# Window flush moved to the head of each window, ring announcements folded into the slot branch, and the attention step reordered across VectorE and TensorE with the spread maxima in another PSUM bank

A Trainium2 kernel in raw Bass, reviewed for correctness before it was run.

## The reference

~~~python
import numpy as np
import jax
import jax.numpy as jnp
def _softmax(x, axis=-1):
    return jax.nn.softmax(x, axis=axis)
def _gelu(x):
    return jax.nn.gelu(x, approximate=True)
def _silu(x):
    return jax.nn.silu(x)
def _sigmoid(x):
    return jax.nn.sigmoid(x)
def _layernorm(x, axis=-1, eps=1e-05):
    m = jnp.mean(x, axis=axis, keepdims=True)
    v = jnp.var(x, axis=axis, keepdims=True)
    return (x - m) / jnp.sqrt(v + eps)
def _scatter_add(tgt, idx, src, axis=0):
    return tgt.at[idx].add(src)
def _segment_sum(src, seg, n):
    return jax.ops.segment_sum(src, seg, n)
kernel_name = 'mk_gnn_resnorm_d2_gnn_r8_72dfe0'
def setup_inputs(seed: int=0):
    np.random.seed(seed)
    _w = jnp.asarray
    def _rec_inputs():
        import jax
        import jax.numpy as jnp
        _gk = jax.random.key(seed)
        x = -0.000202 + 1 * jax.random.normal(jax.random.fold_in(_gk, 1), (6250, 128), jnp.float32)
        src = jax.random.randint(jax.random.fold_in(_gk, 2), (100000,), 0, 6250, jnp.int32)
        dst = jnp.minimum((6250 * jax.random.uniform(jax.random.fold_in(_gk, 3), (100000,)) ** 2.0).astype(jnp.int32), 49999)
        _o = jnp.argsort(dst, stable=True)
        src = src[_o]
        dst = dst[_o]
        edge_attr_128 = -6.47781e-05 + 0.999943 * jax.random.normal(jax.random.fold_in(_gk, 11), (100000, 128), jnp.float32)
        edge_weight = 0.000614103 + 0.999867 * jax.random.normal(jax.random.fold_in(_gk, 13), (100000,), jnp.float32)
        return (x, src, dst, edge_attr_128, edge_weight)
    x, src, dst, edge_attr_128, edge_weight = _rec_inputs()
    def _L0_gnn_setup():
        import jax, jax.numpy as jnp
        import numpy as np
        N_NODES = 6250
        key = jax.random.key(seed)
        ks = jax.random.split(key, 8)
        x = jax.random.normal(ks[0], (N_NODES, 128), dtype=jnp.float32)
        edge_attr = jax.random.normal(ks[1], (200000, 128), dtype=jnp.float32)
        u = jax.random.normal(ks[2], (1, 16), dtype=jnp.float32)
        d_in = 128 + 128 + 16
        W1 = jax.random.normal(ks[3], (d_in, 1024), dtype=jnp.float32) * (1.0 / np.sqrt(d_in))
        b1 = jnp.zeros((1024,), dtype=jnp.float32)
        W2 = jax.random.normal(ks[4], (1024, 128), dtype=jnp.float32) * (1.0 / np.sqrt(1024))
        b2 = jnp.zeros((128,), dtype=jnp.float32)
        edge_index = jax.random.randint(ks[5], (2, 200000), 0, N_NODES, dtype=jnp.int64)
        return {'x': x, 'edge_attr': edge_attr, 'u': u, 'W1': W1, 'b1': b1, 'W2': W2, 'b2': b2, 'edge_index': edge_index}
    _L0_gnn_all = _L0_gnn_setup()
    _L0_gnn_in = {k: v for k, v in _L0_gnn_all.items() if k in ('u', 'W1', 'b1', 'W2', 'b2')}
    del _L0_gnn_all
    def _L1_gnn_setup():
        import jax, jax.numpy as jnp
        import numpy as np
        N, F, H, C = (6250, 128, 4, 32)
        E = 100000
        D = H * C
        def _tconv(x, src, dst, ea, Wq, bq, Wk, bk, Wv, bv, We, Ws, bs):
            n = x.shape[0]
            q = (x @ Wq + bq).reshape(n, H, C)
            k = (x @ Wk + bk).reshape(n, H, C)
            v = (x @ Wv + bv).reshape(n, H, C)
            e = (ea @ We).reshape(-1, H, C)
            kj = k[src] + e
            alpha = jnp.einsum('ehc,ehc->eh', q[dst], kj) / jnp.sqrt(jnp.float32(C))
            amax = jax.ops.segment_max(alpha, dst, num_segments=n)
            ex = jnp.exp(alpha - amax[dst])
            denom = jax.ops.segment_sum(ex, dst, num_segments=n)
            w = ex / (denom[dst] + 1e-16)
            msg = (v[src] + e) * w[:, :, None]
            out = jax.ops.segment_sum(msg, dst, num_segments=n).reshape(n, D)
            return out + x @ Ws + bs
        key = jax.random.key(seed)
        ks = jax.random.split(key, 24)
        s = lambda i, shape, scale: jax.random.normal(ks[i], shape, dtype=jnp.float32) * scale
        inp = {'x': s(0, (N, F), 1.0), 'edge_index': jax.random.randint(ks[1], (2, E), 0, N), 'edge_attr': s(2, (E,), 1.0), 'Wq1': s(3, (F, D), 1.0 / np.sqrt(F)), 'bq1': jnp.zeros((D,), jnp.float32), 'Wk1': s(4, (F, D), 1.0 / np.sqrt(F)), 'bk1': jnp.zeros((D,), jnp.float32), 'Wv1': s(5, (F, D), 1.0 / np.sqrt(F)), 'bv1': jnp.zeros((D,), jnp.float32), 'We1': s(6, (1, D), 1.0), 'Ws1': s(7, (F, D), 1.0 / np.sqrt(F)), 'bs1': jnp.zeros((D,), jnp.float32), 'Wq2': s(8, (D, D), 1.0 / np.sqrt(D)), 'bq2': jnp.zeros((D,), jnp.float32), 'Wk2': s(9, (D, D), 1.0 / np.sqrt(D)), 'bk2': jnp.zeros((D,), jnp.float32), 'Wv2': s(10, (D, D), 1.0 / np.sqrt(D)), 'bv2': jnp.zeros((D,), jnp.float32), 'We2': s(11, (1, D), 1.0), 'Ws2': s(12, (D, D), 1.0 / np.sqrt(D)), 'bs2': jnp.zeros((D,), jnp.float32)}
        return inp
    _L1_gnn_all = _L1_gnn_setup()
    _L1_gnn_in = {k: v for k, v in _L1_gnn_all.items() if k in ('Wq1', 'bq1', 'Wk1', 'bk1', 'Wv1', 'bv1', 'We1', 'Ws1', 'bs1', 'Wq2', 'bq2', 'Wk2', 'bk2', 'Wv2', 'bv2', 'We2', 'Ws2', 'bs2')}
    del _L1_gnn_all
    return {'x': x, 'src': src, 'dst': dst, 'edge_attr_128': edge_attr_128, 'edge_weight': edge_weight, 'L0_gnn_u': _L0_gnn_in['u'], 'L0_gnn_W1': _L0_gnn_in['W1'], 'L0_gnn_b1': _L0_gnn_in['b1'], 'L0_gnn_W2': _L0_gnn_in['W2'], 'L0_gnn_b2': _L0_gnn_in['b2'], 'L1_gnn_Wq1': _L1_gnn_in['Wq1'], 'L1_gnn_bq1': _L1_gnn_in['bq1'], 'L1_gnn_Wk1': _L1_gnn_in['Wk1'], 'L1_gnn_bk1': _L1_gnn_in['bk1'], 'L1_gnn_Wv1': _L1_gnn_in['Wv1'], 'L1_gnn_bv1': _L1_gnn_in['bv1'], 'L1_gnn_We1': _L1_gnn_in['We1'], 'L1_gnn_Ws1': _L1_gnn_in['Ws1'], 'L1_gnn_bs1': _L1_gnn_in['bs1'], 'L1_gnn_Wq2': _L1_gnn_in['Wq2'], 'L1_gnn_bq2': _L1_gnn_in['bq2'], 'L1_gnn_Wk2': _L1_gnn_in['Wk2'], 'L1_gnn_bk2': _L1_gnn_in['bk2'], 'L1_gnn_Wv2': _L1_gnn_in['Wv2'], 'L1_gnn_bv2': _L1_gnn_in['bv2'], 'L1_gnn_We2': _L1_gnn_in['We2'], 'L1_gnn_Ws2': _L1_gnn_in['Ws2'], 'L1_gnn_bs2': _L1_gnn_in['bs2']}
def reference(x, src, dst, edge_attr_128, edge_weight, L0_gnn_u, L0_gnn_W1, L0_gnn_b1, L0_gnn_W2, L0_gnn_b2, L1_gnn_Wq1, L1_gnn_bq1, L1_gnn_Wk1, L1_gnn_bk1, L1_gnn_Wv1, L1_gnn_bv1, L1_gnn_We1, L1_gnn_Ws1, L1_gnn_bs1, L1_gnn_Wq2, L1_gnn_bq2, L1_gnn_Wk2, L1_gnn_bk2, L1_gnn_Wv2, L1_gnn_bv2, L1_gnn_We2, L1_gnn_Ws2, L1_gnn_bs2):
    import jax
    import jax.numpy as jnp
    def _L0_gnn_ref(x, edge_attr, u, W1, b1, W2, b2, edge_index):
        import jax, jax.numpy as jnp
        import numpy as np
        N_NODES = 6250
        n = x.shape[0]
        recv_idx = edge_index[1]
        recv_agg = jax.ops.segment_sum(edge_attr, recv_idx, num_segments=n)
        u_b = jnp.broadcast_to(u, (n, u.shape[-1]))
        collected = jnp.concatenate([recv_agg, x, u_b], axis=-1)
        h = jax.nn.relu(collected @ W1 + b1)
        updated_nodes = h @ W2 + b2
        return updated_nodes
    def _L1_gnn_ref(x, edge_index, edge_attr, Wq1, bq1, Wk1, bk1, Wv1, bv1, We1, Ws1, bs1, Wq2, bq2, Wk2, bk2, Wv2, bv2, We2, Ws2, bs2):
        import jax, jax.numpy as jnp
        import numpy as np
        N, F, H, C = (6250, 128, 4, 32)
        E = 100000
        D = H * C
        def _tconv(x, src, dst, ea, Wq, bq, Wk, bk, Wv, bv, We, Ws, bs):
            n = x.shape[0]
            q = (x @ Wq + bq).reshape(n, H, C)
            k = (x @ Wk + bk).reshape(n, H, C)
            v = (x @ Wv + bv).reshape(n, H, C)
            e = (ea @ We).reshape(-1, H, C)
            kj = k[src] + e
            alpha = jnp.einsum('ehc,ehc->eh', q[dst], kj) / jnp.sqrt(jnp.float32(C))
            amax = jax.ops.segment_max(alpha, dst, num_segments=n)
            ex = jnp.exp(alpha - amax[dst])
            denom = jax.ops.segment_sum(ex, dst, num_segments=n)
            w = ex / (denom[dst] + 1e-16)
            msg = (v[src] + e) * w[:, :, None]
            out = jax.ops.segment_sum(msg, dst, num_segments=n).reshape(n, D)
            return out + x @ Ws + bs
        src, dst = (edge_index[0], edge_index[1])
        ea = edge_attr.reshape(-1, 1)
        h = _tconv(x, src, dst, ea, Wq1, bq1, Wk1, bk1, Wv1, bv1, We1, Ws1, bs1)
        h = jax.nn.relu(h)
        h = _tconv(h, src, dst, ea, Wq2, bq2, Wk2, bk2, Wv2, bv2, We2, Ws2, bs2)
        return jax.nn.relu(h)
    edge_index = jnp.stack([src, dst])
    x = _layernorm(x + _L0_gnn_ref(x, edge_attr_128, L0_gnn_u, L0_gnn_W1, L0_gnn_b1, L0_gnn_W2, L0_gnn_b2, edge_index), axis=-1)
    x = _layernorm(x + _L1_gnn_ref(x, edge_index, edge_weight, L1_gnn_Wq1, L1_gnn_bq1, L1_gnn_Wk1, L1_gnn_bk1, L1_gnn_Wv1, L1_gnn_bv1, L1_gnn_We1, L1_gnn_Ws1, L1_gnn_bs1, L1_gnn_Wq2, L1_gnn_bq2, L1_gnn_Wk2, L1_gnn_bk2, L1_gnn_Wv2, L1_gnn_bv2, L1_gnn_We2, L1_gnn_Ws2, L1_gnn_bs2), axis=-1)
    return x
_drawn_inputs = setup_inputs
def setup_inputs(seed=0):
    import zlib
    import numpy as np
    out = dict(_drawn_inputs(seed))
    spreads = {'L0_gnn_b1': (0.0, 0.1),
     'L0_gnn_b2': (0.0, 0.1),
     'L1_gnn_bq1': (0.0, 0.335),
     'L1_gnn_bk1': (0.0, 0.8),
     'L1_gnn_bv1': (0.0, 0.1),
     'L1_gnn_bs1': (0.0, 0.1),
     'L1_gnn_bq2': (0.0, 0.1),
     'L1_gnn_bk2': (0.0, 0.8),
     'L1_gnn_bv2': (0.0, 0.1),
     'L1_gnn_bs2': (0.0, 0.1)}
    factors = {}
    for name, (base, spread) in spreads.items():
        noise = np.random.default_rng([zlib.crc32(name.encode()), seed]).standard_normal(out[name].shape)
        drawn = base * np.exp(spread * noise) if base else spread * noise
        out[name] = jnp.asarray(drawn.astype(out[name].dtype))
    for name, factor in factors.items():
        out[name] = (out[name] * factor).astype(out[name].dtype)
    return out
~~~

## The kernel before

This version passed the check below.

Parts that the change does not touch are left out, as marked.

~~~python
from contextlib import ExitStack
import concourse.bass as bass
import concourse.mybir as mybir
import numpy as np
F32 = mybir.dt.float32
BF16 = mybir.dt.bfloat16
I32 = mybir.dt.int32
ALU = mybir.AluOpType
ACT = mybir.ActivationFunctionType
AX = mybir.AxisListType
P = 128
NODES, EDGES, FEAT, HEADS = 6250, 100000, 128, 4
HC = FEAT // HEADS
GLOB, HID = 16, 1024
NW = -(-NODES // P)
ROWS = NW * P
NT = -(-EDGES // P)
BODY = 4
HALF = BODY // 2
MIN_BODIES = 2
TABLE = NT + MIN_BODIES * BODY + 2
TB = -(-NT // P)
NCH = HID // P
SLOTS = 4
QW = FEAT + HEADS
HP = HC + 2
PW = HEADS * HP
OUTW = 7
OUT_OF = (-(-OUTW // 2), OUTW // 2)
BIG = float(2 ** 100)
SCALE = float(HC) ** -0.5
EPS = 1e-5
PACK = 1024
SUM_OF_COUNTS = "the bounds stage makes them so"
MAXB = NW * (-(-(NT + 1) // BODY)) + NW * MIN_BODIES
def repeat(ap, axis, n):
    shape = list(ap.shape)
    shape[axis] = n
    return ap.broadcast_to(shape)
def build(nc, x, x_t, src_t, dst_t, dst_r, ew_t, edge_attr, u_t, w1, b1_t, w2, b2,
          wcat1, bcat1, we1, wcat2, bcat2, we2, out):
    kv = [nc.dram_tensor(f"kv{n}", [ROWS, 2 * FEAT], F32).ap() for n in (1, 2)]
    ctx = ExitStack()
    with ctx:
        def sb(name, shape, dt=F32):
            return ctx.enter_context(nc.sbuf_tensor(name, shape, dt))
        def pb(name, shape, dt=F32):
            return ctx.enter_context(nc.psum_tensor(name, shape, dt))
        def sem(name):
            return ctx.enter_context(nc.semaphore(name))
# ... lines 51 to 58 left out
        identb = sb("identb", [P, P], BF16)
        ones = sb("ones", [P, P])
        sel = sb("sel", [P, 2 * HEADS, P], BF16)
        q_all = sb("q_all", [P, NW + 1, QW])
        s_all = sb("s_all", [P, NW + 1, FEAT])
        x1 = sb("x1", [P, NW, FEAT])
        acc_all = sb("acc_all", [P, NW, PW])
        agg_all = acc_all[:, :, 0:FEAT]
        wcat = [sb(f"wcat{n}", [P, 4 * FEAT]) for n in (0, 1)]
        bcat = [sb(f"bcat{n}", [P, 4 * FEAT]) for n in (0, 1)]
        web = [sb(f"web{n}", [P, FEAT]) for n in (0, 1)]
        zerob = sb("zerob", [P, P], BF16)
        ring = sb("ring", [P, SLOTS, BODY, 2 * FEAT])
        epst = sb("epst", [P, 1])
        stats_done = sem("stats_done")
        bank = [pb(f"bank{n}", [P, 512]) for n in range(8)]
        def tile_of(i, w_row, eng):
            first_body, first_tile = w_row
            return nc.s_assert_within(
                first_tile + (i - first_body) * BODY, 0, TABLE - BODY,
                skip_runtime_bounds_check_because="the bodies of a window end at most two bodies past its last tile")
        def window(eng, w):
            return unpack(eng, 0, w)
        def after(eng, w):
            return unpack(eng, 1, w)
        def unpack(eng, row, w):
            both = eng.value_load(tab[0:1, row, bass.ds(w, 1)], min_val=0, max_val=PACK * MAXB + NT)
            a = nc.s_assert_within(eng.snap(both // PACK), 0, MAXB, skip_runtime_bounds_check_because=SUM_OF_COUNTS)
# ... lines 87 to 95 left out
def bounds_stage(nc, ctx, m):
# ... lines 97 to 101 left out
    FAR = 1024.0
    with ExitStack() as c:
        def sb(name, shape, dt=F32):
            return c.enter_context(nc.sbuf_tensor(name, shape, dt))
# ... lines 106 to 121 left out
        loaded = c.enter_context(nc.semaphore("b_loaded"))
        made = c.enter_context(nc.semaphore("b_made"))
        steps = c.enter_context(nc.semaphore("b_steps"))
        turned = c.enter_context(nc.semaphore("b_turned"))
# ... lines 126 to 149 left out
        def _(sp):
# ... lines 151 to 158 left out
            for n, (wc, bc, we) in enumerate((("wcat1", "bcat1", "we1"), ("wcat2", "bcat2", "we2"))):
                sp.dma_start(wcat[n][:, :], m[wc]).then_inc(loaded, 16)
                sp.dma_start(bcat[n][:, :], repeat(m[bc], 0, P)).then_inc(loaded, 16)
                sp.dma_start(web[n][:, :], repeat(m[we], 0, P)).then_inc(loaded, 16)
            sp.wait_ge(loaded, 16 * 11)
        @block.vector
# ... lines 165 to 213 left out
        def _(pe):
# ... lines 215 to 219 left out
            pe.matmul(bank[1][0:1, 0:2 * W1], reach_c[:, :], ident[0:2 * W1, 0:2 * W1],
                      start=True, stop=True).then_inc(turned, 1)
def branch4(eng, i, emit):
    k = eng.snap(i % SLOTS)
    with eng.If(k < 2):
# ... lines 225 to 229 left out
        with eng.If(k < 3):
            emit(2)
        with eng.Else():
            emit(3)
def fill_ring(eng, m, windows, lag, start, landed, per_body, ready):
    window, tile_of = m["window"], m["tile_of"]
    def tell(at):
        def wait(k):
            eng.wait_ge(landed[k], (at // SLOTS) * per_body)
            eng.sem_inc(ready, 1)
        branch4(eng, at, wait)
    def one(i, row):
        t = eng.snap(tile_of(i, row, eng))
        branch4(eng, i, lambda k: start(k, i, t))
        tell(i + SLOTS - lag)
    with eng.Fori(0, windows) as w:
        a, t0 = window(eng, w)
        b, t1 = window(eng, w + 1)
        with eng.Fori(a, b) as i:
            one(i, (a, t0))
    total, first_tile = window(eng, windows)
    return total, first_tile, one, tell
def in_halves(eng, m, first, step, end):
    window = m["window"]
    first((0, 0, (0, window(eng, 0)[1])))
    with eng.Fori(0, NW) as w:
        a, t0 = window(eng, w)
        last, t1 = m["after"](eng, w)
        b = last + 1
        row = (a, t0)
        with eng.Fori(a, last) as i:
            step(0, (i, w, row), (i, w, row), (i + 1, w, row))
            step(1, (i, w, row), (i + 1, w, row), (i + 1, w, row))
        i = last
        ahead = (b, w + 1, (b, t1))
        step(0, (i, w, row), (i, w, row), ahead)
        step(1, (i, w, row), ahead, ahead)
        end(w, 2 * b)
def make_onehot(dve, m, out, s, now):
    i, w, row = now
    t = m["tile_of"](i, row, dve)
    return dve.scalar_tensor_tensor(
        out[:, :, :], repeat(m["iota_n"][:, :].unsqueeze(1), 1, HALF), m["wbase"][:, bass.ds(w, 1)],
        repeat(m["dst_sb"][:, bass.ds(t + HALF * s, HALF)].unsqueeze(2), 2, P), ALU.add, ALU.is_equal)
def collect_stage(nc, m):
    agg_all, ring, bank = (m[k] for k in ("agg_all", "ring", "bank"))
    edge_rows = m["edge_attr"].rearrange("(t p) f -> p t f", p=P)
    LAG = 2
    with ExitStack() as c:
        onehot = [c.enter_context(nc.sbuf_tensor(f"c_onehot{s}", [P, HALF, P], F32)) for s in (0, 1)]
        landed = [c.enter_context(nc.semaphore(f"c_landed{k}")) for k in range(SLOTS)]
        rows_ready, freed, hot, summed, closed, kept = (
            c.enter_context(nc.semaphore(n)) for n in
# ... lines 283 to 285 left out
        def _(sp):
            def load(k, i, t):
                sp.wait_ge(freed, i + 1)
                sp.dma_start(ring[:, k, :, 0:FEAT], edge_rows[:, bass.ds(t, BODY), :]).then_inc(landed[k], 16)
            sp.sem_inc(freed, SLOTS)
            total, _, _, tell = fill_ring(sp, m, NW, LAG, load, landed, 16, rows_ready)
# ... lines 292 to 294 left out
        def _(dve):
            def first(now):
                for s in (0, 1):
                    make_onehot(dve, m, onehot[s], s, now).then_inc(hot, 1)
            def step(s, now, near, far):
                dve.wait_ge(summed, 2 * now[0] + s + 1)
                make_onehot(dve, m, onehot[s], s, far).then_inc(hot, 1)
                if s == 1:
                    dve.sem_inc(freed, 1)
            def end(w, halves):
                dve.wait_ge(closed, w + 1)
                dve.tensor_copy(agg_all[:, bass.ds(w, 1), :].rearrange("p a f -> p (a f)"),
                                bank[0][:, 0:FEAT]).then_inc(kept, 1)
            in_halves(dve, m, first, step, end)
        @block.tensor
        def _(pe):
            def zero(start):
                return pe.matmul(bank[0][:, 0:FEAT], m["zerob"][:, :], m["zerob"][:, :], start=start, stop=not start,
                                 skip_group_check=True)
            with pe.Fori(0, NW) as w:
                a, _ = m["window"](pe, w)
                b, _ = m["window"](pe, w + 1)
                pe.wait_ge(kept, w)
                zero(True)
                with pe.Fori(a, b) as i:
                    for s in (0, 1):
                        if s == 0:
                            pe.wait_ge(rows_ready, i + 1 + LAG)
                        pe.wait_ge(hot, 2 * i + s + 1)
                        for k in range(HALF):
                            rows = ring[:, bass.ds(i % SLOTS, 1), HALF * s + k, 0:FEAT].rearrange("p a f -> p (a f)")
                            last = pe.matmul(bank[0][:, 0:FEAT], onehot[s][:, k, :], rows,
                                             start=False, stop=False, skip_group_check=True)
                        last.then_inc(summed, 1)
                zero(False).then_inc(closed, 1)
def store_projections(dve, chain, m, layer, w, proj, kv_out, prod):
    q_all, s_all, bcat, web = m["q_all"], m["s_all"], m["bcat"][layer], m["web"][layer]
    here = bass.ds(w, 1)
    chain(dve.tensor_tensor(kv_out[:, :], proj[:, FEAT:3 * FEAT], bcat[:, FEAT:3 * FEAT], ALU.add))
    chain(dve.scalar_tensor_tensor(q_all[:, here, 0:FEAT].rearrange("p a f -> p (a f)"), proj[:, 0:FEAT], SCALE,
                                   bcat[:, 0:FEAT], ALU.mult, ALU.add), wait=True)
    chain(dve.tensor_tensor(s_all[:, here, :].rearrange("p a f -> p (a f)"), proj[:, 3 * FEAT:4 * FEAT],
                            bcat[:, 3 * FEAT:4 * FEAT], ALU.add))
    chain(dve.tensor_tensor(prod, q_all[:, here, 0:FEAT].rearrange("p a f -> p (a f)"), web[:, :], ALU.mult), wait=True)
    chain(dve.tensor_reduce(q_all[:, here, FEAT:QW].rearrange("p a h -> p (a h)"),
                            prod.rearrange("p (h c) -> p h c", h=HEADS), AX.X, ALU.add), wait=True)
class Chain:
    def __init__(self, eng, sem, per, turn):
        self.eng, self.sem, self.base, self.n, self.per = eng, sem, turn * per, 0, per
    def __call__(self, ins, wait=False):
        ins.then_inc(self.sem, 1)
        self.n += 1
        if wait:
            self.eng.wait_ge(self.sem, self.base + self.n)
def update_stage(nc, m):
    agg_all, x1, bank, ident = (m[k] for k in ("agg_all", "x1", "bank", "ident"))
    with ExitStack() as c:
        def sb(name, shape, dt=F32):
            return c.enter_context(nc.sbuf_tensor(name, shape, dt))
# ... lines 354 to 375 left out
        (loaded, xt0, xt1, bias_ps, bias, aggw, aggt_ps, aggt, hid_ps, hid, y_ps, steps, stdev, xst_ps, xst, proj_ps,
         kept, stored) = (c.enter_context(nc.semaphore(n)) for n in names)
# ... lines 378 to 380 left out
        PER = 11
        NORMED, KV_DONE = 6, 7
        @block.sync
        def _(sp):
# ... lines 385 to 390 left out
            def load_xt(k, w):
                sp.dma_start(x_tw[:, k, :], m["x_t"][:, bass.ds(w * P, P)]).then_inc(xt_landed[k], 16)
            def store_kv(w):
                sp.wait_ge(steps, PER * w + KV_DONE)
                sp.dma_start(m["kv"][0][bass.ds(w * P, P), :], kv_out[:, :]).then_inc(stored, 16)
            load_xt(0, 0)
            with sp.Fori(0, NW // 2) as pair:
# ... lines 398 to 444 left out
        def _(act):
# ... lines 446 to 460 left out
            def norm(w):
                act.wait_ge(steps, PER * w + 4)
                act.activation(std[:, :], mv[:, 1:2], ACT.Sqrt, bias=m["epst"][:, :]).then_inc(stdev, 1)
                act.wait_ge(steps, PER * w + NORMED)
                act.activation(x1[:, bass.ds(w, 1), :].rearrange("p a f -> p (a f)"), xs[:, :], ACT.Copy).then_inc(kept, 1)
                act.wait_ge(xst_ps, w + 1)
                act.activation(xs_t[:, :], bank[4][:, 0:P], ACT.Copy).then_inc(xst, 1)
# ... lines 468 to 477 left out
        def _(dve):
            dve.wait_ge(loaded, 16 * 8)
            with dve.Fori(0, NW) as w:
                chain = Chain(dve, steps, PER, w)
                xw = x1[:, bass.ds(w, 1), :].rearrange("p a f -> p (a f)")
                dve.wait_ge(y_ps, w + 1)
                chain(dve.tensor_tensor(res[:, :], bank[3][:, 0:FEAT], b2b[:, :], ALU.add), wait=True)
                chain(dve.tensor_tensor(res[:, :], res[:, :], xw, ALU.add), wait=True)
                chain(dve.bn_stats(stats[:, :], res[:, :]), wait=True)
                dve.sem_inc(stats_done, 1)
                chain(dve.bn_aggr(mv[:, :], stats[:, :]), wait=True)
                dve.wait_ge(stdev, w + 1)
                chain(dve.reciprocal(std[:, :], std[:, :]), wait=True)
                chain(dve.tensor_scalar(xs[:, :], res[:, :], mv[:, 0:1], std[:, 0:1], ALU.subtract, ALU.mult))
                dve.wait_ge(proj_ps, w + 1)
                dve.wait_ge(stored, 16 * w)
                store_projections(dve, chain, m, 0, w, bank[5], kv_out, prod[:, :])
def attend_stage(nc, m, layer):
# ... lines 496 to 498 left out
    LAG = 1
    CREDIT = 2 * SLOTS - 2
    with ExitStack() as c:
        def sb(name, shape, dt=F32):
            return c.enter_context(nc.sbuf_tensor(f"a{layer}_{name}", shape, dt))
# ... lines 504 to 521 left out
        landed = [c.enter_context(nc.semaphore(f"a{layer}_landed{k}")) for k in range(SLOTS)]
        (rows_ready, idx_there, begun, filled, hot, hotted, turned_ps, turned, masked, narrowed, q_ps, prodded, dotted,
         ewq_there, scored, score_ps, score_tr, spread, maxed, new_max, falls, decayed, max_ps, shifts, weighed,
         valued, edged, summed, shrunk, added, flushed, reset) = (
            c.enter_context(nc.semaphore(f"a{layer}_{n}")) for n in (
                "rows_ready", "idx_there", "begun", "filled", "hot", "hotted", "turned_ps", "turned", "masked", "narrowed", "q_ps",
                "prodded", "dotted", "ewq_there", "scored", "score_ps", "score_tr", "spread", "maxed", "new_max",
                "falls", "decayed", "max_ps", "shifts", "weighed", "valued", "edged", "summed", "shrunk", "added",
                "flushed", "reset"))
        block = c.enter_context(nc.Block())
        def q_bank(s):
            return bank[2 + s][:, 0:HALF * QW].rearrange("p (t q) -> p t q", t=HALF)
        def max_bank(s):
            return bank[4][:, 2 * P + s * HALF * HEADS:2 * P + (s + 1) * HALF * HEADS]
        @block.gpsimd
        def _(pool):
            def gather(k, i, t):
                pool.wait_ge(valued, 2 * i)
                pool.tensor_copy(idx[:, k, :], src_sb[:, bass.ds(t, BODY)]).then_inc(idx_there, 1)
                pool.wait_ge(idx_there, i + 1)
                pool.sem_inc(begun, 1)
                for n in range(BODY):
                    pool.indirect_dma_start(
                        out=ring[:, k, n, :], out_offset=None, in_=kv_rows[:, :],
                        in_offset=bass.IndirectOffsetOnAxis(ap=idx[:, k, n:n + 1], axis=0)).then_inc(landed[k], 16)
            total, first_tile, one, tell = fill_ring(pool, m, NW, LAG, gather, landed, 16 * BODY, rows_ready)
            one(total, (total, first_tile))
            tell(total + SLOTS)
        @block.vector
        def _(dve):
            def products(s, near):
                i = near[0]
                nth = 2 * i + s + 1
                dve.wait_ge(q_ps, nth)
                if s == 0:
                    dve.wait_ge(rows_ready, i + 1 + LAG)
                dve.tensor_tensor(prod[:, :, :], q_bank(s)[:, :, 0:FEAT],
                                  ring[:, bass.ds(i % SLOTS, 1), HALF * s:HALF * (s + 1), 0:FEAT]
                                  .rearrange("p a t f -> p (a t) f"), ALU.mult).then_inc(prodded, 1)
                dve.wait_ge(prodded, nth)
                dve.tensor_reduce(dots[:, :, :].rearrange("p t h -> p (t h)"),
                                  prod[:, :, :].rearrange("p t (h c) -> p (t h) c", h=HEADS), AX.X,
                                  ALU.add).then_inc(dotted, 1)
                t = m["tile_of"](i, near[2], dve)
                dve.tensor_tensor(ewq[:, :, :], q_bank(s)[:, :, FEAT:QW],
                                  repeat(ew_sb[:, bass.ds(t + HALF * s, HALF)].unsqueeze(2), 2, HEADS),
                                  ALU.mult).then_inc(ewq_there, 1)
            def scores(s, near):
                nth = 2 * near[0] + s + 1
                dve.wait_ge(ewq_there, nth)
                dve.wait_ge(dotted, nth)
                dve.tensor_tensor(score[s][:, 0:HALF * HEADS], dots[:, :, :].rearrange("p t h -> p (t h)"),
                                  ewq[:, :, :].rearrange("p t h -> p (t h)"), ALU.add).then_inc(scored, 1)
            def first(now):
                for buf, value in ((score[0][:, :], 0.0), (score[1][:, :], 0.0), (acc[:, :, :], 0.0),
                                   (bank[7][:, 0:PW], 0.0), (maxes[0][:, 0, :], -2 * BIG)):
                    dve.memset(buf, value).then_inc(filled, 1)
                dve.wait_ge(filled, 5)
                dve.sem_inc(valued, CREDIT)
                for s in (0, 1):
                    make_onehot(dve, m, hotb[s], s, now).then_inc(hot, 1)
                products(0, now)
                scores(0, now)
            def step(s, now, near, far):
                i, w, row = now
                g = 2 * i + s
                products(1 - s, near)
                dve.wait_ge(hotted, g + 1)
                make_onehot(dve, m, hotb[s], s, far).then_inc(hot, 1)
                scores(1 - s, near)
                for k in range(HALF):
                    dve.wait_ge(spread, HALF * g + k + 1)
                    dve.tensor_reduce(maxes[s][:, 1 + k, :],
                                      bank[5 + k][:, :].rearrange("p (h e) -> p h e", h=HEADS), AX.X,
                                      ALU.max).then_inc(maxed, 1)
                dve.wait_ge(maxed, HALF * g + HALF)
                dve.wait_ge(reset, w)
                dve.tensor_reduce(maxes[1 - s][:, 0, :], maxes[s][:, :, :].rearrange("p k h -> p h k"), AX.X,
                                  ALU.max).then_inc(new_max, 1)
                dve.wait_ge(new_max, g + 1)
                dve.tensor_tensor(fall[:, :], maxes[s][:, 0, :], maxes[1 - s][:, 0, :],
                                  ALU.subtract).then_inc(falls, 1)
                dve.wait_ge(summed, g)
                dve.wait_ge(shrunk, g)
                dve.tensor_tensor(acc[:, :, :].rearrange("p h c -> p (h c)"),
                                  acc[:, :, :].rearrange("p h c -> p (h c)"), bank[7][:, 0:PW],
                                  ALU.add).then_inc(added, 1)
                dve.wait_ge(max_ps, g + 1)
                dve.tensor_tensor(shifted[:, :, :].rearrange("p t h -> p (t h)"), score[s][:, 0:HALF * HEADS],
                                  max_bank(s), ALU.subtract).then_inc(shifts, 1)
                dve.wait_ge(decayed, g + 1)
                dve.wait_ge(added, g + 1)
                dve.tensor_tensor(acc[:, :, :], acc[:, :, :], repeat(decay[:, :].unsqueeze(2), 2, HP),
                                  ALU.mult).then_inc(shrunk, 1)
                dve.wait_ge(weighed, g + 1)
                weight = pay[s][:, :, :, HC:HC + 1]
                t = m["tile_of"](i, row, dve)
                dve.tensor_tensor(pay[s][:, :, :, HC + 1:HP].rearrange("p t h a -> p t (h a)"),
                                  weight.rearrange("p t h a -> p t (h a)"),
                                  repeat(ew_sb[:, bass.ds(t + HALF * s, HALF)].unsqueeze(2), 2, HEADS),
                                  ALU.mult).then_inc(edged, 1)
                v = ring[:, bass.ds(i % SLOTS, 1), HALF * s:HALF * (s + 1), FEAT:2 * FEAT]
                dve.tensor_tensor(pay[s][:, :, :, 0:HC], v.rearrange("p a t (h c) -> p (a t) h c", h=HEADS),
                                  repeat(weight, 3, HC), ALU.mult).then_inc(valued, 1)
            def end(w, halves):
                dve.memset(maxes[0][:, 0, :], -2 * BIG).then_inc(reset, 1)
                dve.wait_ge(summed, halves)
                dve.wait_ge(shrunk, halves)
                dve.tensor_tensor(acc_all[:, bass.ds(w, 1), :].rearrange("p a c -> p (a c)"),
                                  acc[:, :, :].rearrange("p h c -> p (h c)"), bank[7][:, 0:PW],
                                  ALU.add).then_inc(flushed, 1)
            in_halves(dve, m, first, step, end)
        @block.tensor
        def _(pe):
            def turn(s, nth):
                pe.wait_ge(hot, nth)
                for k in range(HALF):
                    last = pe.matmul(bank[s][:, k * P:(k + 1) * P], hotb[s][:, k, :], identb[:, :], start=True, stop=True)
                last.then_inc(turned_ps, 1)
            def fetch_q(s, nth, w):
                pe.wait_ge(turned, nth)
                q = q_all[:, bass.ds(w, 1), :].rearrange("p a q -> p (a q)")
                for k in range(HALF):
                    last = pe.matmul(q_bank(s)[:, k, :], hot_t[s][:, k, :], q, start=True, stop=True)
                last.then_inc(q_ps, 1)
            def turn_scores(s, nth):
                pe.wait_ge(scored, nth)
                pe.transpose(bank[4][:, s * P:(s + 1) * P], score[s][:, :], ident[:, :]).then_inc(score_ps, 1)
            def spread_scores(s, nth):
                pe.wait_ge(masked, nth)
                pe.wait_ge(score_tr, nth)
                for k in range(HALF):
                    pe.matmul(bank[5 + k][:, :], identb[:, :], repeat(mask[s][:, k, :].unsqueeze(1), 1, HEADS),
                              start=True, stop=False)
                    for h in range(HEADS):
                        last = pe.matmul(bank[5 + k][:, h * P:(h + 1) * P], sel[:, k * HEADS + h, :],
                                         score_t[s][:, :], start=False, stop=(h == HEADS - 1))
                    last.then_inc(spread, 1)
            def first(now):
                for s in (0, 1):
                    turn(s, s + 1)
                    fetch_q(s, s + 1, 0)
                turn_scores(0, 1)
                spread_scores(0, 1)
            def step(s, now, near, far):
                g = 2 * now[0] + s
                pe.wait_ge(narrowed, g + 1)
                turn(s, g + 3)
                turn_scores(1 - s, g + 2)
                fetch_q(s, g + 3, far[1])
                pe.wait_ge(score_tr, g + 2)
                pe.wait_ge(new_max, g + 1)
                for k in range(HALF):
                    last = pe.matmul(max_bank(s)[:, k * HEADS:(k + 1) * HEADS], hot_tb[s][:, k, :],
                                     maxes[1 - s][:, 0, :], start=True, stop=True)
                last.then_inc(max_ps, 1)
                spread_scores(1 - s, g + 2)
                pe.wait_ge(valued, CREDIT + g + 1)
                pe.wait_ge(edged, g + 1)
                pe.wait_ge(hotted, g + 1)
                pe.wait_ge(added, g + 1)
                for k in range(HALF):
                    last = pe.matmul(bank[7][:, 0:PW], hotf[s][:, k, :],
                                     pay[s][:, k, :, :].rearrange("p h c -> p (h c)"),
                                     start=(k == 0), stop=(k == HALF - 1))
                last.then_inc(summed, 1)
            in_halves(pe, m, first, step, lambda w, halves: None)
        @block.scalar
        def _(act):
            def widen(s, nth):
                act.wait_ge(hot, nth)
                act.activation(hotf[s][:, :, :], hotb[s][:, :, :], ACT.Copy).then_inc(hotted, 1)
            def copy_turned(s, nth):
                act.wait_ge(turned_ps, nth)
                here = bank[s][:, 0:HALF * P]
                act.activation(hot_t[s][:, :, :].rearrange("p t e -> p (t e)"), here, ACT.Copy).then_inc(turned, 1)
                act.activation(mask[s][:, :, :].rearrange("p t e -> p (t e)"), here, ACT.Copy, scale=BIG,
                               bias=-BIG).then_inc(masked, 1)
            def narrow(s):
                act.activation(hot_tb[s][:, :, :].rearrange("p t e -> p (t e)"), bank[s][:, 0:HALF * P],
                               ACT.Copy).then_inc(narrowed, 1)
            def copy_scores(s, nth):
                act.wait_ge(score_ps, nth)
                act.activation(score_t[s][:, :], bank[4][:, s * P:(s + 1) * P], ACT.Copy).then_inc(score_tr, 1)
            def first(now):
                act.activation(zero[:, :], m["epst"][:, :], ACT.Exp)
                for s in (0, 1):
# ... lines 709 to 711 left out
                copy_scores(0, 1)
            def step(s, now, near, far):
                g = 2 * now[0] + s
                act.wait_ge(summed, g)
# ... lines 716 to 721 left out
                act.activation(decay[:, :], fall[:, :], ACT.Exp).then_inc(decayed, 1)
                act.wait_ge(shifts, g + 1)
                act.activation(pay[s][:, :, :, HC:HC + 1].rearrange("p t h a -> p t (h a)"), shifted[:, :, :],
                               ACT.Exp).then_inc(weighed, 1)
                narrow(s)
            in_halves(act, m, first, step, lambda w, halves: None)
def project_stage(nc, m):
    bank, ident, s_all, acc_all = (m[k] for k in ("bank", "ident", "s_all", "acc_all"))
    PER_WINDOW = 5
    PER_GROUP = 6 + OUTW * PER_WINDOW
    with ExitStack() as c:
        def sb(name, shape, dt=F32):
            return c.enter_context(nc.sbuf_tensor(f"p_{name}", shape, dt))
# ... lines 735 to 737 left out
        kv_out = [sb(f"kv_out{k}", [P, 2 * FEAT]) for k in (0, 1)]
        prod = sb("prod", [P, FEAT])
        steps, ht_ps, ht, proj_ps, stored0, stored1 = (
            c.enter_context(nc.semaphore(f"p_{n}")) for n in
            ("steps", "ht_ps", "ht", "proj_ps", "stored0", "stored1"))
        stored = (stored0, stored1)
        block = c.enter_context(nc.Block())
        @block.vector
        def _(dve):
            with dve.Fori(0, NW // OUTW) as group:
                chain = Chain(dve, steps, PER_GROUP, group)
                weigh_messages(dve, chain, m, 0, bass.ds(group * OUTW, OUTW), rden, msg)
                for n in range(OUTW):
                    dve.wait_ge(proj_ps, group * OUTW + n + 1)
                    dve.wait_ge(stored[n % 2], group * (16 * OUT_OF[n % 2]) + 16 * (n // 2))
                    store_projections(dve, chain, m, 1, group * OUTW + n, bank[2 + n % 2], kv_out[n % 2], prod[:, :])
        @block.tensor
        def _(pe):
            with pe.Fori(0, NW // OUTW) as group:
                for n in range(OUTW):
                    nth = group * OUTW + n
                    if n == 0:
                        pe.wait_ge(steps, group * PER_GROUP + 6)
                    else:
                        pe.wait_ge(steps, group * PER_GROUP + 6 + max(n - 1, 0) * PER_WINDOW)
                    pe.transpose(bank[n % 2][:, 0:P], msg[:, n, :], ident[:, :]).then_inc(ht_ps, 1)
                    pe.wait_ge(ht, nth + 1)
                    pe.matmul(bank[2 + n % 2][:, :], h_t[n % 2][:, :], m["wcat"][1][:, :], start=True,
                              stop=True).then_inc(proj_ps, 1)
        @block.scalar
        def _(act):
            with act.Fori(0, NW // OUTW) as group:
                for n in range(OUTW):
                    act.wait_ge(ht_ps, group * OUTW + n + 1)
                    act.activation(h_t[n % 2][:, :], bank[n % 2][:, 0:P], ACT.Relu).then_inc(ht, 1)
        @block.sync
        def _(sp):
            with sp.Fori(0, NW // OUTW) as group:
                for n in range(OUTW):
                    sp.wait_ge(steps, group * PER_GROUP + 6 + n * PER_WINDOW + 1)
                    sp.dma_start(m["kv"][1][bass.ds((group * OUTW + n) * P, P), :],
                                 kv_out[n % 2][:, :]).then_inc(stored[n % 2], 16)
            for k in (0, 1):
                sp.wait_ge(stored[k], 16 * OUT_OF[k] * (NW // OUTW))
def weigh_messages(dve, chain, m, layer, here, rden, msg):
    acc = m["acc_all"][:, here, :].rearrange("p w (h c) -> p (w h) c", h=HEADS)
    msg_h = msg[:, :, :].rearrange("p w (h c) -> p (w h) c", h=HEADS)
    chain(dve.tensor_scalar(rden[:, :].unsqueeze(2), acc[:, :, HC:HC + 1], 1e-16, None, ALU.add))
    chain(dve.tensor_tensor(msg[:, :, :].rearrange("p w (h c) -> p w h c", h=HEADS),
                            repeat(m["web"][layer][:, :].rearrange("p (h c) -> p h c", h=HEADS).unsqueeze(1), 1, OUTW),
                            repeat(m["acc_all"][:, here, :].rearrange("p w (h c) -> p w h c", h=HEADS)
                                   [:, :, :, HC + 1:HP], 3, HC), ALU.mult), wait=True)
    chain(dve.reciprocal(rden[:, :], rden[:, :]))
    chain(dve.tensor_tensor(msg_h, msg_h, acc[:, :, 0:HC], ALU.add), wait=True)
    chain(dve.tensor_tensor(msg_h, msg_h, repeat(rden[:, :].unsqueeze(2), 2, HC), ALU.mult), wait=True)
    chain(dve.tensor_tensor(msg[:, :, :], msg[:, :, :], m["s_all"][:, here, :], ALU.add), wait=True)
def output_stage(nc, m):
    x1 = m["x1"]
    PER_GROUP = 6 + 1 + 2 * OUTW + 1 + OUTW
    with ExitStack() as c:
        def sb(name, shape, dt=F32):
            return c.enter_context(nc.sbuf_tensor(f"o_{name}", shape, dt))
        rden = sb("rden", [P, OUTW * HEADS])
        msg = sb("msg", [P, OUTW, FEAT])
        stats = sb("stats", [P, OUTW, 6])
        mv = sb("mv", [P, OUTW, 2])
        std = sb("std", [P, OUTW])
        rows = sb("rows", [P, OUTW, FEAT])
        steps, stdev, stored, seen = (c.enter_context(nc.semaphore(f"o_{n}")) for n in
                                      ("steps", "stdev", "stored", "seen"))
        block = c.enter_context(nc.Block())
        @block.vector
        def _(dve):
            with dve.Fori(0, NW // OUTW) as group:
                chain = Chain(dve, steps, PER_GROUP, group)
                here = bass.ds(group * OUTW, OUTW)
                weigh_messages(dve, chain, m, 1, here, rden, msg)
                flat = "p w f -> p (w f)"
                chain(dve.scalar_tensor_tensor(msg[:, :, :].rearrange(flat), msg[:, :, :].rearrange(flat), 0.0,
                                               x1[:, here, :].rearrange(flat), ALU.max, ALU.add), wait=True)
                for n in range(OUTW):
                    chain(dve.bn_stats(stats[:, n, :], msg[:, n, :]))
                dve.wait_ge(steps, chain.base + chain.n)
                dve.sem_inc(seen, 1)
                for n in range(OUTW):
                    chain(dve.bn_aggr(mv[:, n, :], stats[:, n, :]))
                dve.wait_ge(stdev, group + 1)
                chain(dve.reciprocal(std[:, :], std[:, :]), wait=True)
                dve.wait_ge(stored, 16 * group)
                for n in range(OUTW):
                    chain(dve.tensor_scalar(rows[:, n, :], msg[:, n, :], mv[:, n, 0:1], std[:, n:n + 1],
                                            ALU.subtract, ALU.mult), wait=(n == OUTW - 1))
        @block.scalar
        def _(act):
            with act.Fori(0, NW // OUTW) as group:
                act.wait_ge(steps, group * PER_GROUP + 7 + 2 * OUTW)
                act.activation(std[:, :], mv[:, :, 1:2].rearrange("p w a -> p (w a)"), ACT.Sqrt,
                               bias=m["epst"][:, :]).then_inc(stdev, 1)
        @block.sync
        def _(sp):
            out_rows = m["out"].rearrange("(w p) f -> p w f", p=P)
            with sp.Fori(0, NW // OUTW) as group:
                sp.wait_ge(steps, group * PER_GROUP + PER_GROUP)
                sp.dma_start(out_rows[:, bass.ds(group * OUTW, OUTW), :], rows[:, :, :]).then_inc(stored, 16)
            sp.wait_ge(stored, 16 * (NW // OUTW))
_SHAPES = ("x", "x_t", "src_t", "dst_t", "dst_r", "ew_t", "edge_attr", "u_t", "w1", "b1_t", "w2", "b2",
           "wcat1", "bcat1", "we1", "wcat2", "bcat2", "we2")
def kernel(**inp):
# ... lines 846 to 874 left out
    args = [nc.dram_tensor(f"in_{k}", arrays[k].shape, mybir.dt.from_np(arrays[k].dtype), kind="ExternalInput").ap()
            for k in _SHAPES]
    out = nc.dram_tensor("out_0", (ROWS, FEAT), F32, kind="ExternalOutput").ap()
# ... lines 878 to 881 left out
~~~

## The change

The change shortens the critical path of the edge loops. Each window now begins by flushing the window before it, so `acc_all` gains a leading slot and window `w` lives in slot `w + 1`. `fill_ring` starts a body and announces an earlier one inside the same four-way branch. In the attention step the running maximum is sent to TensorE before the next half's scores are transposed. The per-edge maxima move from bank 4 to bank 7, so they no longer wait for ScalarE's copy of the scores.

~~~diff
--- before.py
+++ after.py
@@ -61,10 +61,10 @@
         sel = sb("sel", [P, 2 * HEADS, P], BF16)
         q_all = sb("q_all", [P, NW + 1, QW])
         s_all = sb("s_all", [P, NW + 1, FEAT])
         x1 = sb("x1", [P, NW, FEAT])
-        acc_all = sb("acc_all", [P, NW, PW])
-        agg_all = acc_all[:, :, 0:FEAT]
+        acc_all = sb("acc_all", [P, NW + 1, PW])
+        agg_all = acc_all[:, 1:NW + 1, 0:FEAT]
         wcat = [sb(f"wcat{n}", [P, 4 * FEAT]) for n in (0, 1)]
         bcat = [sb(f"bcat{n}", [P, 4 * FEAT]) for n in (0, 1)]
         web = [sb(f"web{n}", [P, FEAT]) for n in (0, 1)]
         zerob = sb("zerob", [P, P], BF16)
@@ -232,17 +232,20 @@
         with eng.Else():
             emit(3)
 def fill_ring(eng, m, windows, lag, start, landed, per_body, ready):
     window, tile_of = m["window"], m["tile_of"]
+    def one(i, row):
+        t = eng.snap(tile_of(i, row, eng))
+        def slot(k):
+            start(k, i, t)
+            eng.wait_ge(landed[(k - lag) % SLOTS], ((i + SLOTS - lag) // SLOTS) * per_body)
+            eng.sem_inc(ready, 1)
+        branch4(eng, i, slot)
     def tell(at):
         def wait(k):
             eng.wait_ge(landed[k], (at // SLOTS) * per_body)
             eng.sem_inc(ready, 1)
         branch4(eng, at, wait)
-    def one(i, row):
-        t = eng.snap(tile_of(i, row, eng))
-        branch4(eng, i, lambda k: start(k, i, t))
-        tell(i + SLOTS - lag)
     with eng.Fori(0, windows) as w:
         a, t0 = window(eng, w)
         b, t1 = window(eng, w + 1)
         with eng.Fori(a, b) as i:
@@ -256,16 +259,17 @@
         a, t0 = window(eng, w)
         last, t1 = m["after"](eng, w)
         b = last + 1
         row = (a, t0)
+        end(w, 2 * a)
         with eng.Fori(a, last) as i:
             step(0, (i, w, row), (i, w, row), (i + 1, w, row))
             step(1, (i, w, row), (i + 1, w, row), (i + 1, w, row))
         i = last
         ahead = (b, w + 1, (b, t1))
         step(0, (i, w, row), (i, w, row), ahead)
         step(1, (i, w, row), ahead, ahead)
-        end(w, 2 * b)
+    end(NW, 2 * window(eng, NW)[0])
 def make_onehot(dve, m, out, s, now):
     i, w, row = now
     t = m["tile_of"](i, row, dve)
     return dve.scalar_tensor_tensor(
@@ -302,20 +306,22 @@
                 if s == 1:
                     dve.sem_inc(freed, 1)
             def end(w, halves):
                 dve.wait_ge(closed, w + 1)
-                dve.tensor_copy(agg_all[:, bass.ds(w, 1), :].rearrange("p a f -> p (a f)"),
+                dve.tensor_copy(m["acc_all"][:, bass.ds(w, 1), 0:FEAT].rearrange("p a f -> p (a f)"),
                                 bank[0][:, 0:FEAT]).then_inc(kept, 1)
             in_halves(dve, m, first, step, end)
         @block.tensor
         def _(pe):
             def zero(start):
                 return pe.matmul(bank[0][:, 0:FEAT], m["zerob"][:, :], m["zerob"][:, :], start=start, stop=not start,
                                  skip_group_check=True)
+            zero(True)
+            zero(False).then_inc(closed, 1)
             with pe.Fori(0, NW) as w:
                 a, _ = m["window"](pe, w)
                 b, _ = m["window"](pe, w + 1)
-                pe.wait_ge(kept, w)
+                pe.wait_ge(kept, w + 1)
                 zero(True)
                 with pe.Fori(a, b) as i:
                     for s in (0, 1):
                         if s == 0:
@@ -531,9 +537,9 @@
         block = c.enter_context(nc.Block())
         def q_bank(s):
             return bank[2 + s][:, 0:HALF * QW].rearrange("p (t q) -> p t q", t=HALF)
         def max_bank(s):
-            return bank[4][:, 2 * P + s * HALF * HEADS:2 * P + (s + 1) * HALF * HEADS]
+            return bank[7][:, 2 * P + s * HALF * HEADS:2 * P + (s + 1) * HALF * HEADS]
         @block.gpsimd
         def _(pool):
             def gather(k, i, t):
                 pool.wait_ge(valued, 2 * i)
@@ -557,59 +563,62 @@
                     dve.wait_ge(rows_ready, i + 1 + LAG)
                 dve.tensor_tensor(prod[:, :, :], q_bank(s)[:, :, 0:FEAT],
                                   ring[:, bass.ds(i % SLOTS, 1), HALF * s:HALF * (s + 1), 0:FEAT]
                                   .rearrange("p a t f -> p (a t) f"), ALU.mult).then_inc(prodded, 1)
-                dve.wait_ge(prodded, nth)
-                dve.tensor_reduce(dots[:, :, :].rearrange("p t h -> p (t h)"),
-                                  prod[:, :, :].rearrange("p t (h c) -> p (t h) c", h=HEADS), AX.X,
-                                  ALU.add).then_inc(dotted, 1)
                 t = m["tile_of"](i, near[2], dve)
                 dve.tensor_tensor(ewq[:, :, :], q_bank(s)[:, :, FEAT:QW],
                                   repeat(ew_sb[:, bass.ds(t + HALF * s, HALF)].unsqueeze(2), 2, HEADS),
                                   ALU.mult).then_inc(ewq_there, 1)
+            def sum_heads(s, near):
+                dve.wait_ge(prodded, 2 * near[0] + s + 1)
+                dve.tensor_reduce(dots[:, :, :].rearrange("p t h -> p (t h)"),
+                                  prod[:, :, :].rearrange("p t (h c) -> p (t h) c", h=HEADS), AX.X,
+                                  ALU.add).then_inc(dotted, 1)
             def scores(s, near):
                 nth = 2 * near[0] + s + 1
                 dve.wait_ge(ewq_there, nth)
                 dve.wait_ge(dotted, nth)
                 dve.tensor_tensor(score[s][:, 0:HALF * HEADS], dots[:, :, :].rearrange("p t h -> p (t h)"),
                                   ewq[:, :, :].rearrange("p t h -> p (t h)"), ALU.add).then_inc(scored, 1)
             def first(now):
                 for buf, value in ((score[0][:, :], 0.0), (score[1][:, :], 0.0), (acc[:, :, :], 0.0),
-                                   (bank[7][:, 0:PW], 0.0), (maxes[0][:, 0, :], -2 * BIG)):
+                                   (bank[7][:, 0:PW], 0.0)):
                     dve.memset(buf, value).then_inc(filled, 1)
-                dve.wait_ge(filled, 5)
+                dve.wait_ge(filled, 4)
                 dve.sem_inc(valued, CREDIT)
                 for s in (0, 1):
                     make_onehot(dve, m, hotb[s], s, now).then_inc(hot, 1)
                 products(0, now)
+                sum_heads(0, now)
                 scores(0, now)
             def step(s, now, near, far):
                 i, w, row = now
                 g = 2 * i + s
                 products(1 - s, near)
                 dve.wait_ge(hotted, g + 1)
                 make_onehot(dve, m, hotb[s], s, far).then_inc(hot, 1)
-                scores(1 - s, near)
                 for k in range(HALF):
                     dve.wait_ge(spread, HALF * g + k + 1)
                     dve.tensor_reduce(maxes[s][:, 1 + k, :],
                                       bank[5 + k][:, :].rearrange("p (h e) -> p h e", h=HEADS), AX.X,
                                       ALU.max).then_inc(maxed, 1)
                 dve.wait_ge(maxed, HALF * g + HALF)
-                dve.wait_ge(reset, w)
+                dve.wait_ge(reset, w + 1)
                 dve.tensor_reduce(maxes[1 - s][:, 0, :], maxes[s][:, :, :].rearrange("p k h -> p h k"), AX.X,
                                   ALU.max).then_inc(new_max, 1)
+                sum_heads(1 - s, near)
                 dve.wait_ge(new_max, g + 1)
                 dve.tensor_tensor(fall[:, :], maxes[s][:, 0, :], maxes[1 - s][:, 0, :],
                                   ALU.subtract).then_inc(falls, 1)
+                scores(1 - s, near)
+                dve.wait_ge(max_ps, g + 1)
+                dve.tensor_tensor(shifted[:, :, :].rearrange("p t h -> p (t h)"), score[s][:, 0:HALF * HEADS],
+                                  max_bank(s), ALU.subtract).then_inc(shifts, 1)
                 dve.wait_ge(summed, g)
                 dve.wait_ge(shrunk, g)
                 dve.tensor_tensor(acc[:, :, :].rearrange("p h c -> p (h c)"),
                                   acc[:, :, :].rearrange("p h c -> p (h c)"), bank[7][:, 0:PW],
                                   ALU.add).then_inc(added, 1)
-                dve.wait_ge(max_ps, g + 1)
-                dve.tensor_tensor(shifted[:, :, :].rearrange("p t h -> p (t h)"), score[s][:, 0:HALF * HEADS],
-                                  max_bank(s), ALU.subtract).then_inc(shifts, 1)
                 dve.wait_ge(decayed, g + 1)
                 dve.wait_ge(added, g + 1)
                 dve.tensor_tensor(acc[:, :, :], acc[:, :, :], repeat(decay[:, :].unsqueeze(2), 2, HP),
                                   ALU.mult).then_inc(shrunk, 1)
@@ -623,8 +632,9 @@
                 v = ring[:, bass.ds(i % SLOTS, 1), HALF * s:HALF * (s + 1), FEAT:2 * FEAT]
                 dve.tensor_tensor(pay[s][:, :, :, 0:HC], v.rearrange("p a t (h c) -> p (a t) h c", h=HEADS),
                                   repeat(weight, 3, HC), ALU.mult).then_inc(valued, 1)
             def end(w, halves):
+                dve.wait_ge(filled, 4)
                 dve.memset(maxes[0][:, 0, :], -2 * BIG).then_inc(reset, 1)
                 dve.wait_ge(summed, halves)
                 dve.wait_ge(shrunk, halves)
                 dve.tensor_tensor(acc_all[:, bass.ds(w, 1), :].rearrange("p a c -> p (a c)"),
@@ -666,16 +676,15 @@
             def step(s, now, near, far):
                 g = 2 * now[0] + s
                 pe.wait_ge(narrowed, g + 1)
                 turn(s, g + 3)
-                turn_scores(1 - s, g + 2)
-                fetch_q(s, g + 3, far[1])
-                pe.wait_ge(score_tr, g + 2)
                 pe.wait_ge(new_max, g + 1)
                 for k in range(HALF):
                     last = pe.matmul(max_bank(s)[:, k * HEADS:(k + 1) * HEADS], hot_tb[s][:, k, :],
                                      maxes[1 - s][:, 0, :], start=True, stop=True)
                 last.then_inc(max_ps, 1)
+                turn_scores(1 - s, g + 2)
+                fetch_q(s, g + 3, far[1])
                 spread_scores(1 - s, g + 2)
                 pe.wait_ge(valued, CREDIT + g + 1)
                 pe.wait_ge(edged, g + 1)
                 pe.wait_ge(hotted, g + 1)
@@ -745,9 +754,9 @@
         @block.vector
         def _(dve):
             with dve.Fori(0, NW // OUTW) as group:
                 chain = Chain(dve, steps, PER_GROUP, group)
-                weigh_messages(dve, chain, m, 0, bass.ds(group * OUTW, OUTW), rden, msg)
+                weigh_messages(dve, chain, m, 0, group * OUTW, rden, msg)
                 for n in range(OUTW):
                     dve.wait_ge(proj_ps, group * OUTW + n + 1)
                     dve.wait_ge(stored[n % 2], group * (16 * OUT_OF[n % 2]) + 16 * (n // 2))
                     store_projections(dve, chain, m, 1, group * OUTW + n, bank[2 + n % 2], kv_out[n % 2], prod[:, :])
@@ -778,20 +787,21 @@
                     sp.dma_start(m["kv"][1][bass.ds((group * OUTW + n) * P, P), :],
                                  kv_out[n % 2][:, :]).then_inc(stored[n % 2], 16)
             for k in (0, 1):
                 sp.wait_ge(stored[k], 16 * OUT_OF[k] * (NW // OUTW))
-def weigh_messages(dve, chain, m, layer, here, rden, msg):
-    acc = m["acc_all"][:, here, :].rearrange("p w (h c) -> p (w h) c", h=HEADS)
+def weigh_messages(dve, chain, m, layer, first, rden, msg):
+    slots = bass.ds(first + 1, OUTW)
+    acc = m["acc_all"][:, slots, :].rearrange("p w (h c) -> p (w h) c", h=HEADS)
     msg_h = msg[:, :, :].rearrange("p w (h c) -> p (w h) c", h=HEADS)
     chain(dve.tensor_scalar(rden[:, :].unsqueeze(2), acc[:, :, HC:HC + 1], 1e-16, None, ALU.add))
     chain(dve.tensor_tensor(msg[:, :, :].rearrange("p w (h c) -> p w h c", h=HEADS),
                             repeat(m["web"][layer][:, :].rearrange("p (h c) -> p h c", h=HEADS).unsqueeze(1), 1, OUTW),
-                            repeat(m["acc_all"][:, here, :].rearrange("p w (h c) -> p w h c", h=HEADS)
+                            repeat(m["acc_all"][:, slots, :].rearrange("p w (h c) -> p w h c", h=HEADS)
                                    [:, :, :, HC + 1:HP], 3, HC), ALU.mult), wait=True)
     chain(dve.reciprocal(rden[:, :], rden[:, :]))
     chain(dve.tensor_tensor(msg_h, msg_h, acc[:, :, 0:HC], ALU.add), wait=True)
     chain(dve.tensor_tensor(msg_h, msg_h, repeat(rden[:, :].unsqueeze(2), 2, HC), ALU.mult), wait=True)
-    chain(dve.tensor_tensor(msg[:, :, :], msg[:, :, :], m["s_all"][:, here, :], ALU.add), wait=True)
+    chain(dve.tensor_tensor(msg[:, :, :], msg[:, :, :], m["s_all"][:, bass.ds(first, OUTW), :], ALU.add), wait=True)
 def output_stage(nc, m):
     x1 = m["x1"]
     PER_GROUP = 6 + 1 + 2 * OUTW + 1 + OUTW
     with ExitStack() as c:
@@ -810,9 +820,9 @@
         def _(dve):
             with dve.Fori(0, NW // OUTW) as group:
                 chain = Chain(dve, steps, PER_GROUP, group)
                 here = bass.ds(group * OUTW, OUTW)
-                weigh_messages(dve, chain, m, 1, here, rden, msg)
+                weigh_messages(dve, chain, m, 1, group * OUTW, rden, msg)
                 flat = "p w f -> p (w f)"
                 chain(dve.scalar_tensor_tensor(msg[:, :, :].rearrange(flat), msg[:, :, :].rearrange(flat), 0.0,
                                                x1[:, here, :].rearrange(flat), ALU.max, ALU.add), wait=True)
                 for n in range(OUTW):
~~~

## The check

The check is the build for the chip, then a run in the instruction-level simulator with its race detector on. The run must end, and the outputs must be finite and agree with the reference within bounds. The ways it can end:

A. it passes
B. a data race: two accesses to the same memory (SBUF, PSUM or DRAM) that nothing orders, a PSUM bank conflict among them
C. a semaphore race: a wait that different increments can meet, or an increment or clear that is not ordered with a wait and can change what the wait sees
D. deadlock or hang: instructions wait on each other for ever, whether the build finds the cycle, the simulator stops, or the run times out
E. NaN or inf turns up in an output or on the way
F. wrong values: finite, but they differ from the reference by more than the check allows
G. a read of memory that was never written or still holds another tile's data, or an access out of bounds
H. the build refuses the kernel: no space, an operand or instruction that the hardware rules do not allow, or a check of the builder such as low-precision accumulation
I. the chip stops the program with an error

## The review, before the run

**Bank 7, now shared by sums and maxima.** This is the riskiest edit.
- TensorE writes columns 0:136 (sums) and 256:272 (`max_bank`). VectorE reads both.
- The max matmul of step g waits `new_max >= g+1`. VectorE issues that after step g-1's `added` and `shifts` reads, and after any flush in `end`.
- `shifted` waits `max_ps >= g+1`. TensorE's next access to bank 7 is the sum matmul, which waits `added >= g+1`, and that add follows `shifted` on VectorE. No two accesses overlap.
- The max matmul's `start=True` falls between sum g-1 and the add that reads it. The Trainium skill's PSUM page says such a start clears written-bits over the bank and leaves data alone. `fetch_q` already relies on this: two starts in one bank, both results read.
- Each sum group opens at k=0 and closes at k=1 with nothing between.

**Bank 4.** Only score transposes (PE) and `copy_scores` (ACT) remain. `spread_scores` waits `score_tr` before the next transpose, so the removed `pe.wait_ge(score_tr, g + 2)` protects nothing else.

**Cycle search in step g.**
- VectorE reaches `new_max` using `q_ps g+2`, `hotted g+1` and spreads through `2g+2`. The spreads and `q_ps` come from TensorE's step g-1 or `first`.
- TensorE then issues the max matmul, needing only `narrowed`, `hot g+3` and `new_max`.
- VectorE produces `scored g+2` before it waits `max_ps`. TensorE's `turn_scores` therefore proceeds, ScalarE copies, and `decayed` follows.
- `turn` is still ahead of `fetch_q`. No cycle appears.

**Banks 5 and 6.** `spread_scores` comes after the `new_max` wait, so both reductions have finished.

**Maxima buffer.** The memset of `maxes[0][:, 0, :]` moved into `end`. TensorE's last read of that row is covered by the previous step's `max_ps` wait. Resets number w+1 in window w, matching `dve.wait_ge(reset, w + 1)`.

**Flush.** `end(w, 2 * a)` waits for exactly the steps of earlier windows. At w=0 it waits for zero and reads memset zeros after `filled` reaches 4. The final `end(NW, ...)` writes slot 49 of 50. `acc` is still cleared by the zero decay.

**Collect counts.** The extra zero pair makes `closed` 1 before the loop. `end(0)` makes `kept` 1, and window 0 waits for `kept >= 1`. Totals are `closed` = `kept` = 50, matching the last wait `NW + 1`. Bank 0 is reopened only after VectorE's copy.

**Indices.** `agg_all` starts at slot 1. `weigh_messages` reads `first + 1` over 7 slots, at most 43..49. `s_all` keeps the old index. The extra SBUF is 544 bytes per partition.

**Ring.** `(k - lag) % SLOTS` equals the old `(i + SLOTS - lag) % SLOTS`, with the same threshold and the same order after `start`. `tell` still serves the tail.

**VectorE temporaries.**
- `sum_heads` waits `prodded`; `scores` waits `dotted` and `ewq_there`; `fall` waits `new_max`.
- `score[1-s]` is rewritten after the previous transpose, proved by the spread wait.
- `dots` is rewritten after spreads that depend on the earlier `scored`.

**Least trusted place.** `ewq` is now rewritten in `products` without the intervening `prodded` wait.
- For g >= 1, `q_ps g+2` comes from a `fetch_q` behind `turn_scores`, which waited `scored g+1`, so the old read is finished.
- At step 0, `q_ps 2` comes from `first`, before any transpose. The write after the read in `scores(0)` rests on VectorE's program order alone.
- That is a write after a read on one in-order engine. The skill's VectorE page warns about read-after-write there, and every such pair here has a wait.

Numerics are unchanged: the same operations in the same accumulation order.

Chances: A 82%, B 7%, C 1%, D 4%, E 1%, F 2%, G 1%, H 2%, I 0%.

Forecast: A

## The result

The version failed with a data race.

~~~text
RaceCondition: Single-core race (core 0)
WRITE(a0_ewq) without proper synchronization with prior op READ(a0_ewq) which is DVE instruction #1091, but this WRITE is only synchronized with DVE instructions through #1090.
Prior Instruction I-1558 : DVE TensorTensor wait:S[a0_dotted]>=1 out=[dt.float32@a0_score0_set:[[128, 128], [1, 8]]] in=[dt.float32@a0_dots_set:[[8, 128], [1, 8]], dt.float32@a0_ewq_set:[[8, 128], [1, 8]]] op=AluOpType.add  update:S[a0_scored]++1
Current Instruction I-1628 : DVE TensorTensor out=[dt.float32@a0_ewq_set:[[8, 128], [1, 8]]] in=[dt.float32@bank3_set+128:[[512, 128], [132, 2], [1, 4]], dt.float32@ew_sb_set:R[DVE_tmp_1641][[792, 128], [1, 2], [0, 4]]] op=AluOpType.mult  update:S[a0_ewq_there]++1
~~~

## The repair

A later version passed the same check. Against the failing version:

~~~diff
--- before.py
+++ after.py
@@ -587,18 +587,19 @@
                 dve.sem_inc(valued, CREDIT)
                 for s in (0, 1):
                     make_onehot(dve, m, hotb[s], s, now).then_inc(hot, 1)
                 products(0, now)
                 sum_heads(0, now)
                 scores(0, now)
             def step(s, now, near, far):
                 i, w, row = now
                 g = 2 * i + s
+                dve.wait_ge(scored, g + 1)
                 products(1 - s, near)
                 dve.wait_ge(hotted, g + 1)
                 make_onehot(dve, m, hotb[s], s, far).then_inc(hot, 1)
                 for k in range(HALF):
                     dve.wait_ge(spread, HALF * g + k + 1)
                     dve.tensor_reduce(maxes[s][:, 1 + k, :],
                                       bank[5 + k][:, :].rearrange("p (h e) -> p h e", h=HEADS), AX.X,
                                       ALU.max).then_inc(maxed, 1)
                 dve.wait_ge(maxed, HALF * g + HALF)
~~~

## Why

**The two accesses.** The read is `scores(0, now)` in VectorE's `first`. It writes `score[0]`, waits `dotted >= 1`, and reads `dots` and `ewq`. The message shows the same: output `a0_score0_set`, wait `S[a0_dotted]>=1`. The write is the `ewq` multiply in `products(1, near)` of step 0. Its input is `bank3`, which is `q_bank(1)`. There is one `ewq` buffer for both halves, so half 1 overwrites what half 0 read.

**What used to order them.** Before the change, `products` ran in this order:
- the `prod` multiply
- `dve.wait_ge(prodded, nth)`
- the head reduction into `dots`
- the `ewq` multiply

In step 0 that wait asks for the `prod` multiply of half 1, which VectorE issues after `scores(0, now)`. The message counts synchronisation as "through" an instruction number. Waiting for a later VectorE instruction therefore also covered the earlier read of `ewq`.

**What the change did.** The wait and the reduction moved to `sum_heads`, and the `ewq` multiply stayed in `products`. It now directly follows the `prod` multiply, with no wait between. At step 0 the waits that VectorE meets between the read and the write are these:
- `end(0, 0)` waits `filled >= 4`, met by memsets issued before `scores`, and then `summed >= 0` and `shrunk >= 0`, which are always true.
- `products(1, near)` waits `q_ps >= 2`. TensorE raises it in `first`, in `fetch_q(1, 2, 0)`, before `turn_scores(0, 1)` waits for `scored`. So it proves nothing about `scores`.
- The `rows_ready` wait applies only to half 0.

The newest VectorE instruction known to be complete is then the one `dotted >= 1` proved, the reduction just before `scores`. That fits "synchronized with DVE instructions through #1090" while the read is #1091. That #1090 is the reduction is inferred from code order.

**Why only step 0.** In each step, `scores(1 - s, near)` comes before the add that raises `added`, and `dve.wait_ge(added, g + 1)` follows. By the next step's `products`, a later VectorE instruction has been waited for. For g >= 1, `q_ps >= g + 2` also comes from a `fetch_q` behind TensorE's wait for `scored >= g + 1`. The prologue `first` has neither cover. By the code, the second attention layer would have the same gap, but the run stopped at layer 0.

**The repair.** It is one line at the head of `step`: `dve.wait_ge(scored, g + 1)`. The reading instruction itself raises `scored`: once in `first` and once per step, so g + 1 increments have been issued when step g begins. At g = 0 the wait asks for exactly the `scores(0, now)` increment. The value cannot block, because every increment it needs stands earlier in VectorE's own order. This is a real edge from the end of the read to the write. In later steps it adds no needed ordering.

The repaired version passed with nothing else altered. The bank 7 move, the `acc_all` slot shift, the `fill_ring` fold, the early flush and TensorE's new order therefore needed no mending to pass. A wait for `scored >= 1` placed once after `scores(0, now)` in `first` should serve as well; not run.

## On a chip

Harm on a chip looks unlikely, but it was not run. The Trainium skill's VectorE page reports stale data for an unsynchronised read after a write on that engine, and says one intervening VectorE instruction removed it; it shows no failure for a write after an earlier instruction's read. In the code three VectorE compute instructions stand between this read and this write: the memset, the flush add and the `prod` multiply.

## The review in hindsight

The review named the cause and chose another letter. Its "Least trusted place" says that `ewq` is now rewritten "without the intervening `prodded` wait" and that "At step 0, `q_ps 2` comes from `first`, before any transpose." Both are right, and its argument for g >= 1 also holds.

The step that went wrong is the dismissal: "That is a write after a read on one in-order engine." It assumed without checking that the race detector accepts program order for this pair. The page it leaned on speaks of read-after-write and does not exempt the reverse. The check asks for something that orders the two accesses, and the review had just shown that no semaphore did.

The earlier version also pointed the other way: its `prodded` wait stood between every `scores` read and the next `ewq` write, and that version passed. Having found the one trip where the removed wait was the only cover, the review should have forecast B.

## What to carry to other kernels

When a same-engine wait moves, list every later instruction it used to cover, not only the reader it names. Under this race detector, a wait on a late VectorE instruction also orders that engine's earlier reads before later writes of a reused buffer. Test the first trip after a prologue separately, because the waits that cover the steady state may not have occurred yet. Under this race detector, program order on VectorE alone did not order a write after a read: look for a wait, ahead of the write, on the reader or on a later VectorE instruction.
